# Moving start-up work between engines: the weight ReLU of images 2 and 3 to GpSimd, one PSUM evacuation to VectorE, and the variance and deviation of image 2 earlier

A Trainium2 kernel in raw Bass, reviewed for correctness before it was run.

## The reference

~~~python
import numpy as np
import jax
import jax.numpy as jnp
def _softmax(x, axis=-1):
    return jax.nn.softmax(x, axis=axis)
def _gelu(x):
    return jax.nn.gelu(x, approximate=True)
def _silu(x):
    return jax.nn.silu(x)
def _sigmoid(x):
    return jax.nn.sigmoid(x)
def _layernorm(x, axis=-1, eps=1e-05):
    m = jnp.mean(x, axis=axis, keepdims=True)
    v = jnp.var(x, axis=axis, keepdims=True)
    return (x - m) / jnp.sqrt(v + eps)
def _scatter_add(tgt, idx, src, axis=0):
    return tgt.at[idx].add(src)
def _segment_sum(src, seg, n):
    return jax.ops.segment_sum(src, seg, n)
kernel_name = 'mk_conv_preact_d1_conv_nchw512_r2_c320a2'
def setup_inputs(seed: int=0):
    np.random.seed(seed)
    _w = jnp.asarray
    def _rec_inputs():
        import jax
        import jax.numpy as jnp
        _gk = jax.random.key(seed)
        x = -9.26e-05 + 0.9999 * jax.random.normal(jax.random.fold_in(_gk, 1), (32, 256, 48, 48), jnp.float32)
        return x
    x = _rec_inputs()
    def _L0_conv_setup():
        import jax, jax.numpy as jnp
        import numpy as np
        K = 3
        M = 4
        key = jax.random.key(seed)
        ks = jax.random.split(key, 10)
        N, C, H, W = (32, 256, 48, 48)
        Cm = C // M
        P = 256
        sc = 0.05
        x = jax.random.normal(ks[0], (N, C, H, W), jnp.float32)
        Wc = jax.random.normal(ks[1], (Cm, C), jnp.float32) * sc
        bc = jax.random.normal(ks[2], (Cm,), jnp.float32) * sc
        Wkk = jax.random.normal(ks[3], (K * K,), jnp.float32) * sc
        bkk = jax.random.normal(ks[4], (K * K,), jnp.float32) * sc
        Wck = jax.random.normal(ks[5], (Cm, 2), jnp.float32) * sc
        bck = jax.random.normal(ks[6], (Cm,), jnp.float32) * sc
        b_ad = jax.random.normal(ks[7], (Cm,), jnp.float32) * sc
        Wf = jax.random.normal(ks[8], (P, Cm), jnp.float32) * sc
        bf = jax.random.normal(ks[9], (P,), jnp.float32) * sc
        return {'x': x, 'Wc': Wc, 'bc': bc, 'Wkk': Wkk, 'bkk': bkk, 'Wck': Wck, 'bck': bck, 'b_ad': b_ad, 'Wf': Wf, 'bf': bf}
    _L0_conv_all = _L0_conv_setup()
    _L0_conv_in = {k: v for k, v in _L0_conv_all.items() if k in ('Wc', 'bc', 'Wkk', 'bkk', 'Wck', 'bck', 'b_ad', 'Wf', 'bf')}
    del _L0_conv_all
    return {'x': x, 'L0_conv_Wc': _L0_conv_in['Wc'], 'L0_conv_bc': _L0_conv_in['bc'], 'L0_conv_Wkk': _L0_conv_in['Wkk'], 'L0_conv_bkk': _L0_conv_in['bkk'], 'L0_conv_Wck': _L0_conv_in['Wck'], 'L0_conv_bck': _L0_conv_in['bck'], 'L0_conv_b_ad': _L0_conv_in['b_ad'], 'L0_conv_Wf': _L0_conv_in['Wf'], 'L0_conv_bf': _L0_conv_in['bf']}
def reference(x, L0_conv_Wc, L0_conv_bc, L0_conv_Wkk, L0_conv_bkk, L0_conv_Wck, L0_conv_bck, L0_conv_b_ad, L0_conv_Wf, L0_conv_bf):
    import jax
    import jax.numpy as jnp
    def _L0_conv_ref(x, Wc, bc, Wkk, bkk, Wck, bck, b_ad, Wf, bf):
        import jax, jax.numpy as jnp
        import numpy as np
        K = 3
        M = 4
        N, C, H, W = x.shape
        Cm = Wc.shape[0]
        k = K
        pad = (k - 1) // 2
        f = jax.nn.relu(jnp.einsum('oc,nchw->nohw', Wc, x) + bc[None, :, None, None])
        gk1 = jax.nn.relu(jnp.mean(x, axis=(2, 3)) @ Wc.T + bc)
        g_kern = (gk1[:, :, None] * Wkk[None, None, :] + bkk[None, None, :]).reshape(N, Cm, k, k)
        xm = x.reshape(N, C, k, H // k, k, W // k).max(axis=(3, 5))
        sk = jax.nn.relu(jnp.einsum('oc,nckl->nokl', Wc, xm) + bc[None, :, None, None])
        gs = jnp.stack([g_kern, sk], axis=2)
        dynW = jax.nn.relu(jnp.einsum('oj,ncjkl->nockl', Wck, gs) + bck[None, :, None, None, None])
        def conv_one(fn, wn):
            return jax.lax.conv_general_dilated(fn[None], wn, window_strides=(1, 1), padding=[(pad, pad), (pad, pad)])[0]
        y = jax.vmap(conv_one)(f, dynW) + b_ad[None, :, None, None]
        out = jnp.einsum('oc,nchw->nohw', Wf, y) + bf[None, :, None, None]
        return out
    def _gn(v, G=32, eps=1e-05):
        B_, C_, H_, W_ = v.shape
        g = v.reshape(B_, G, C_ // G, H_, W_)
        m = jnp.mean(g, axis=(2, 3, 4), keepdims=True)
        s = jnp.var(g, axis=(2, 3, 4), keepdims=True)
        return ((g - m) / jnp.sqrt(s + eps)).reshape(v.shape)
    def _ln_c(v, eps=1e-06):
        m = jnp.mean(v, axis=1, keepdims=True)
        s = jnp.var(v, axis=1, keepdims=True)
        return (v - m) / jnp.sqrt(s + eps)
    def _ln_t(v, eps=1e-05):
        m = jnp.mean(v, axis=-1, keepdims=True)
        s = jnp.var(v, axis=-1, keepdims=True)
        return (v - m) / jnp.sqrt(s + eps)
    def _to_tokens(v):
        B_, C_, H_, W_ = v.shape
        return v.reshape(B_, C_, H_ * W_).transpose(0, 2, 1)
    def _from_tokens(t, like):
        B_, C_, H_, W_ = like.shape
        return t.transpose(0, 2, 1).reshape(B_, C_, H_, W_)
    x = x + _L0_conv_ref(_gn(x), L0_conv_Wc, L0_conv_bc, L0_conv_Wkk, L0_conv_bkk, L0_conv_Wck, L0_conv_bck, L0_conv_b_ad, L0_conv_Wf, L0_conv_bf)
    return x
_drawn_inputs = setup_inputs
def setup_inputs(seed=0):
    import zlib
    import numpy as np
    out = dict(_drawn_inputs(seed))
    spreads = {}
    factors = {'L0_conv_bc': 4.168,
     'L0_conv_Wkk': 64.0,
     'L0_conv_bkk': 8.0,
     'L0_conv_b_ad': 8.0,
     'L0_conv_bf': 4.329}
    for name, (base, spread) in spreads.items():
        noise = np.random.default_rng([zlib.crc32(name.encode()), seed]).standard_normal(out[name].shape)
        drawn = base * np.exp(spread * noise) if base else spread * noise
        out[name] = jnp.asarray(drawn.astype(out[name].dtype))
    for name, factor in factors.items():
        out[name] = (out[name] * factor).astype(out[name].dtype)
    return out
~~~

## The kernel before

This version passed the check below.

Parts that the change does not touch are left out, as marked.

~~~python
from contextlib import ExitStack
import numpy as np
import concourse.bass as bass
import concourse.mybir as mybir
from concourse.alu_op_type import AluOpType as ALU
ACT = mybir.ActivationFunctionType
F32 = mybir.dt.float32
F16 = mybir.dt.float16
BF16 = mybir.dt.bfloat16
I32 = mybir.dt.int32
AX = mybir.AxisListType
P = 128
HALVES = 2
SIDE = 48
PIX = SIDE * SIDE
C = P * HALVES
CM = 64
K = 3
TAPS = K * K
TERMS = 3
BLOCK = SIDE // K
GROUP = 8
EPS = 1e-5
HROWS = SIDE // 2
HPIX = HROWS * SIDE
CHUNKS = 3
CROWS = HROWS // CHUNKS
CPIX = CROWS * SIDE
MAIN_ROWS = 10
MAIN = MAIN_ROWS * SIDE
REST_ROWS = HROWS - 2 * MAIN_ROWS
REST = REST_ROWS * SIDE
STACK_ROWS = 2 * (REST_ROWS + 1)
LEFT = 2
PITCH = LEFT + SIDE + 2
RING = 7
AHEAD = 5
MEAN, NEG = TAPS, TAPS + 1
FEATS = TAPS + 2
SQ = FEATS
STATS = FEATS + 1
ROOM = 16
HPAD = HPIX + ROOM
XN_BOUND = 136.0
F16_SAFE = 30000.0
EXPONENT_BITS = 0x7F800000
BANK = 512
CONV_BANKS = (0, 1)
REST_BANK = 6
LAST_REST_BANK = 4
WARM = (11, 2, 9)
F_BANK = 2
STATS_BANK = 5
KK_AT = 16
SHARED_AT = 32
SHARED = 4
OUT_UNITS = ((0, 0, 6), (0, 1, 2), (0, 2, 2), (1, 0, SHARED), (1, 2, 6), (1, 1, 2))
AIDED = (3,)
ORDER = (1, 0, 2, 3, 4, 5)
PENULT_UNITS = ((0, 0, 6), (0, 1, 2), (0, 2, SHARED), (1, 0, 6), (1, 2, 2), (1, 1, 6))
PENULT_AIDED = (3, 5)
LAST_UNITS = ((0, 2, 2), (1, 2, SHARED), (0, 0, 0), (0, 1, 2), (1, 0, 6), (1, 1, SHARED))
LAST_AIDED = (2,)
EARLY = 3
SPLIT = (0, 1)
STRIPS = 6
STRIP = PIX // STRIPS
SUMS = 2
PIECE_AT = (0, 4, TAPS)
UNAIDED = 2
PIECES = ((0, MAIN, 0), (MAIN, MAIN, HPAD + REST), (2 * MAIN, REST, 2 * MAIN))
def count(images, add, per=1):
    return images * per + add
def wait(eng, sem, images, add=0, per=1):
    if count(images, add, per) > 0:
        eng.wait_ge(sem, count(images, add, per))
CONST_COLS = {
    "wc_t": HALVES * CM,
    "bc": 1,
    "kk": 2 * TAPS,
    "ck": 3 * CM,
    "bc_row": CM,
    "group_sum": CM,
    "neg_scale": 2,
    "ones": P,
    "wf_t": HALVES * P,
    "b_ad": 1,
    "bf": HALVES,
}
def build(nc, x, consts, out):
    N = x.shape[0]
    assert N > RING
    ctx = ExitStack()
    with ctx:
        def sb(name, shape, dt=F32):
            return ctx.enter_context(nc.sbuf_tensor(name, shape, dt))
        def sem(name):
            return ctx.enter_context(nc.semaphore(name))
        const = sb("const", [P, sum(CONST_COLS.values())])
        first = dict(zip(CONST_COLS, np.cumsum([0, *CONST_COLS.values()]).tolist()))
        def part(name):
            return const[:, first[name]:first[name] + CONST_COLS[name]]
        bcs, bads, bfs, bcr = (part(name) for name in ("bc", "b_ad", "bf", "bc_row"))
        gsum, neg_scale, ones = (part(name) for name in ("group_sum", "neg_scale", "ones"))
        wct = part("wc_t").rearrange("p (t o) -> p t o", t=HALVES)
# ... lines 106 to 112 left out
        X = sb("X", [P, RING * HALVES * 2 * HPAD + 2 * BLOCK * SIDE])
        spare = sb("spare", [P, 2])
        lone = sb("lone", [P, 2, 2 * MAIN])
        unused = sb("unused", [P, HALVES, 2, HPIX], BF16)
        feats = sb("feats", [P, 2, HALVES, STATS])
# ... lines 118 to 122 left out
        f_bias = sb("f_bias", [P, 2])
        dyn_a = sb("dyn_a", [P, TAPS, CM])
        wc_abs = dyn_a[:, 0:HALVES, :]
        dyn_b = sb("dyn_b", [P, TAPS, CM])
        dyn_hi = sb("dyn_hi", [P, 2, TAPS, CM], F16)
        dyn_lo = sb("dyn_lo", [P, 2, TAPS, CM], F16)
# ... lines 129 to 133 left out
        Y = sb("Y", [P, 2, HPIX])
# ... lines 135 to 137 left out
        ps = ctx.enter_context(nc.psum_tensor("ps", [P, 8, BANK], F32))
        pst = ps[:, STATS_BANK, :]
        const_in = sem("const_in")
        late_in = sem("late_in")
# ... lines 142 to 175 left out
        dyn_hi_ready = sem("dyn_hi_ready")
        dyn_relu = sem("dyn_relu")
        dyn_lo_ready = sem("dyn_lo_ready")
        f_mm = sem("f_mm")
        f_evac = sem("f_evac")
        flo_ready = sem("flo_ready")
        stacked = [sem(f"stacked_{b}") for b in range(RING)]
        main_mm = sem("main_mm")
        rest_mm = sem("rest_mm")
        y_main = sem("y_main")
        y_last = sem("y_last")
        y_rest = sem("y_rest")
# ... lines 188 to 193 left out
        DYN_STEPS, NORM_STEPS, UNITS = 4, 3, len(OUT_UNITS)
        PIECES_OF_SUMS, EARLY_STEPS = len(PIECE_AT) - 1, 3
# ... lines 196 to 225 left out
        def direct(n):
            order = ORDER if n < N - 2 else range(UNITS)
            return tuple(k for k in order if k not in aided(n))
        def results(n, k):
            return sum(len(direct(m)) for m in range(n)) + direct(n).index(k) + 1
# ... lines 231 to 246 left out
        def unit_psum(piece, bank):
            at = unit_at(bank)
            return ps[:, bank:bank + 2, at:at + PIECES[piece][1]]
        def unit_lone(n, k):
            return lone[:, evacuations(n, k) % 2, :].rearrange("p (b f) -> p b f", b=2)
        block = ctx.enter_context(nc.Block())
        @block.sync
        def _(sp):
# ... lines 255 to 272 left out
            def store_unit(n, k):
                t, piece, _ = units(n)[k]
                _, width, _ = PIECES[piece]
                at = (0, PIX - 2 * MAIN, 2 * MAIN)[piece]
                wait_result(n, k)
                sp.dma_start(od[n, :, t, at:at + 2 * width].rearrange("p (b f) -> p b f", b=2),
# ... lines 279 to 327 left out
            for b in range(RING):
                for t in range(HALVES):
                    more = {(N - 1) % RING: 2, (N - 2) % RING: 2 * t}.get(b, 0)
                    sp.wait_ge(stored[b][t], 16 * (len(range(b, N, RING)) + more))
        @block.gpsimd
        def _(pool):
            nc.gpsimd.memset(spare[:], 0.0).then_inc(pads_zero, 1)
            nc.gpsimd.memset(feats[:], 0.0).then_inc(pads_zero, 1)
            nc.gpsimd.memset(f_hi[:], 0.0).then_inc(pads_zero, 1)
            nc.gpsimd.memset(f_lo[:], 0.0).then_inc(pads_zero, 1)
            def kernel_weights():
                pool.wait_ge(const_in, 16)
                pool.wait_ge(late_in, 16)
                pool.wait_ge(bounds_ready, 1)
                nc.gpsimd.tensor_scalar(kk[:, 0, :], kk[:, 0, :], bnd[:, 5:6], None, ALU.mult) \
                    .then_inc(scale_step, 1)
                nc.gpsimd.tensor_scalar(ck[:], ck[:], bnd[:, 12:13], None, ALU.mult).then_inc(scale_step, 1)
                pool.wait_ge(scale_step, 2)
                nc.gpsimd.tensor_scalar(ck[:, 1, :], ck[:, 1, :], bnd[:, 5:6], None, ALU.mult) \
                    .then_inc(weights_ready, 1)
                w0, b0 = (ck[:, k:k + 1, :].to_broadcast([P, TAPS, CM]) for k in (0, 2))
                by_gain, by_one = (kk[:, k, :].unsqueeze(2).to_broadcast([P, TAPS, CM]) for k in range(2))
                nc.gpsimd.tensor_tensor(per_gain, w0, by_gain, ALU.mult).then_inc(early_const, 1)
                nc.gpsimd.tensor_tensor(beside, w0, by_one, ALU.mult).then_inc(scale_step, 1)
                pool.wait_ge(scale_step, 3)
                nc.gpsimd.tensor_tensor(beside, beside, b0, ALU.add).then_inc(early_const, 1)
            def output_weights():
                pool.wait_ge(bias_mm, 1)
                nc.gpsimd.tensor_scalar(wft[:], wft[:], bnd[:, 5:6], bnd[:, 13:14], ALU.mult, ALU.mult) \
                    .then_inc(out_weights, 1)
            def add_to_x(n, k, t, piece, bank):
                out = unit_out(n % RING, t, piece)
                pool.wait_ge(evacuated, evacuations(n, k))
                nc.gpsimd.tensor_tensor(out, out, unit_lone(n, k), ALU.add).then_inc(added, 1)
            def add_x(k, n):
                if inside(n) and k in aided(n):
                    pool.wait_ge(wcn_ready, count(min(n + 3, N - 1), 1))
                    add_to_x(n, k, *units(n)[k])
            def weight_sums(n):
                u, lap = n % RING, n // RING
                if not inside(n):
                    return
                m = n - SUMS
                pool.wait_ge(gains_ready, count(m, 1))
                wait(pool, dyn_lo_ready, n)
                w0 = ck[:, 0:1, :].to_broadcast([P, TAPS, CM])
                w1 = ck[:, 1:2, :].to_broadcast([P, TAPS, CM])
                b0 = ck[:, 2:3, :].to_broadcast([P, TAPS, CM])
                g = pool_g[:, n % 2, :].unsqueeze(2).to_broadcast([P, TAPS, CM])
                s = mean_act[:, n % 2, 0:TAPS].unsqueeze(2).to_broadcast([P, TAPS, CM])
                nc.gpsimd.tensor_tensor(dyn_a[:], w0, g, ALU.mult).then_inc(dyn_step, 1)
                nc.gpsimd.tensor_tensor(dyn_b[:], w1, s, ALU.mult).then_inc(dyn_step, 1)
                pool.wait_ge(dyn_step, count(m, 2, DYN_STEPS))
                nc.gpsimd.tensor_tensor(dyn_a[:], dyn_a[:], dyn_b[:], ALU.add).then_inc(dyn_step, 1)
                pool.wait_ge(dyn_step, count(m, 3, DYN_STEPS))
                nc.gpsimd.tensor_tensor(dyn_a[:], dyn_a[:], b0, ALU.add).then_inc(dyn_step, 1)
            def f_low(n):
                u, lap = n % RING, n // RING
                if inside(n):
                    pool.wait_ge(f_evac, count(n, 2, 2))
                    if n < SUMS:
                        pool.wait_ge(early_step, count(n, 1) * PIECES_OF_SUMS * EARLY_STEPS)
                    inner = (slice(None), n % 2, slice(1, 1 + HROWS), slice(LEFT, LEFT + SIDE))
                    nc.gpsimd.tensor_tensor(f_lo[inner], f32[:], f_hi[inner], ALU.subtract) \
                        .then_inc(flo_ready, 1)
            def weights_low(n):
                u, lap = n % RING, n // RING
                if inside(n):
                    pool.wait_ge(dyn_hi_ready, highs_done(n))
                    pool.wait_ge(dyn_relu, count(n, 1))
                    wait(pool, rest_mm, n, -1)
                    nc.gpsimd.tensor_tensor(dyn_lo[:, n % 2], dyn_b[:], dyn_hi[:, n % 2], ALU.subtract) \
                        .then_inc(dyn_lo_ready, 1)
            kernel_weights()
            for n in range(SUMS):
                f_low(n)
                weights_low(n)
                if n == 0:
                    output_weights()
            for i in range(1, N):
                add_x(3, i - 2)
                weight_sums(i + 1)
                weights_low(i + 1)
                f_low(i + 1)
            for n in (N - 2, N - 1):
                for k in aided(n):
                    add_x(k, n)
        @block.scalar
        def _(act):
            act.wait_ge(pads_zero, 1)
            nc.scalar.activation(spare[:, 1:2], spare[:, 0:1], ACT.Sqrt)
            def leave(n, k, t, piece, bank):
                wait(act, added, evacuations(n, k) - 2)
                act.wait_ge(out_mm, count(n, k + 1, UNITS))
                act.wait_ge(bias_known, HALVES)
                nc.scalar.activation(unit_lone(n, k), unit_psum(piece, bank), ACT.Identity,
                                     bias=out_bias[:, t:t + 1]).then_inc(evacuated, 1)
            def unit(k, n):
                if inside(n) and k in aided(n):
                    leave(n, k, *units(n)[k])
            def y_main_out(n):
                u, lap = n % RING, n // RING
                if inside(n):
                    act.wait_ge(main_mm, count(n, 1))
                    nc.scalar.activation(Y[:, n % 2, 0:2 * MAIN].rearrange("p (b f) -> p b f", b=2),
                                         ps[:, 0:2, 0:MAIN], ACT.Identity).then_inc(y_main, 1)
            def square_sum(t, n, ahead=0):
                u, lap = n % RING, n // RING
# ... lines 436 to 481 left out
            def output_bias():
                act.wait_ge(bias_mm, 1)
                for t in range(HALVES):
                    nc.scalar.activation(out_bias[:, t:t + 1], ps[:, REST_BANK + 1, t:t + 1], ACT.Identity,
                                         bias=bfs[:, t:t + 1]).then_inc(bias_known, 1)
            def deviation(n):
                u, lap = n % RING, n // RING
                if inside(n):
# ... lines 490 to 496 left out
                    act.wait_ge(maxima, count(n, 2 * HALVES, 2 * HALVES))
                    if n in SPLIT:
                        act.wait_ge(mean_kept, splits(n))
                    at = half(u, 0)
                    room = X[:, at:at + HALVES * 2 * HPAD].rearrange("p (t s f) -> p t s f", t=HALVES, s=2)
                    nc.scalar.activation(
                        room[:, :, :, HPIX:HPIX + FEATS],
                        feats[:, n % 2, :, 0:FEATS].unsqueeze(2).to_broadcast([P, HALVES, 2, FEATS]),
                        ACT.Identity, bias=neg_mean[:, n % 2, 0:1]).then_inc(feats_read, 1)
            def f_high(n):
                u, lap = n % RING, n // RING
                act.wait_ge(relu_ready, count(n, 1))
                wait(act, rest_mm, n, -1)
                if n == 0:
                    act.wait_ge(pads_zero, 4)
                act.wait_ge(f_mm, count(n, CHUNKS, CHUNKS))
                src = ps[:, F_BANK:F_BANK + CHUNKS, 0:CPIX].rearrange("p b (r w) -> p b r w", w=SIDE)
                rows = f_hi[:, n % 2, 1:1 + HROWS, LEFT:LEFT + SIDE]
                nc.scalar.activation(rows.rearrange("p (b r) w -> p b r w", b=CHUNKS), src, ACT.Relu,
                                     bias=f_bias[:, n % 2:n % 2 + 1]).then_inc(f_evac, 1)
            def f_full(n):
                src = ps[:, F_BANK:F_BANK + CHUNKS, 0:CPIX].rearrange("p b (r w) -> p b r w", w=SIDE)
                wait(act, flo_ready, n)
                nc.scalar.activation(f32[:].rearrange("p (b r) w -> p b r w", b=CHUNKS), src, ACT.Relu,
                                     bias=f_bias[:, n % 2:n % 2 + 1]).then_inc(f_evac, 1)
            def f_out(n):
                if inside(n):
                    f_high(n)
                    f_full(n)
            def weights_high(n):
                u, lap = n % RING, n // RING
                if inside(n):
                    act.wait_ge(dyn_step, count(n - SUMS, DYN_STEPS, DYN_STEPS))
                    wait(act, rest_mm, n, -1)
                    nc.scalar.activation(dyn_hi[:, n % 2], dyn_a[:], ACT.Relu).then_inc(dyn_hi_ready, 1)
                    nc.scalar.activation(dyn_b[:], dyn_a[:], ACT.Relu).then_inc(dyn_relu, 1)
            def early_high(n, piece):
                taps = slice(PIECE_AT[piece], PIECE_AT[piece + 1])
                act.wait_ge(early_step, count(n * PIECES_OF_SUMS + piece, EARLY_STEPS, EARLY_STEPS))
                nc.scalar.activation(dyn_hi[:, n % 2, taps, :], dyn_a[:, taps, :], ACT.Relu) \
                    .then_inc(dyn_hi_ready, 1)
            def early_relu(n):
                nc.scalar.activation(dyn_b[:], dyn_a[:], ACT.Relu).then_inc(dyn_relu, 1)
            copy_kk()
            own_mean(0)
            own_squares(0)
            spread_square(0)
            keep_mean(0)
            deviation(0)
            own_mean(1)
            own_squares(1)
            features(0)
            output_bias()
            f_high(0)
            early_high(0, 0)
            f_full(0)
            early_high(0, 1)
            early_relu(0)
            channel_mean(0, 2)
            spread_square(1)
            keep_mean(1)
            deviation(1)
            channel_mean(1, 2)
            y_main_out(0)
            square_sum(0, 2)
            features(1)
            f_high(1)
            early_high(1, 0)
            f_full(1)
            early_high(1, 1)
            early_relu(1)
            square_sum(1, 2)
            channel_mean(0, 3)
            deviation(2)
            features(2)
            channel_mean(1, 3)
            channel_mean(0, 4, 2)
            f_out(2)
            y_main_out(1)
            weights_high(2)
            square_sum(0, 3, 1)
            square_sum(1, 3)
            deviation(3)
            features(3)
            channel_mean(1, 4)
            channel_mean(0, 5, 2)
            channel_mean(1, 5, 2)
            f_out(3)
            y_main_out(2)
            weights_high(3)
            square_sum(0, 4, 1)
            square_sum(1, 4, 1)
            for i in range(EARLY, N):
                deviation(i + 1)
                features(i + 1)
                square_sum(0, i + 2)
                square_sum(1, i + 2)
                channel_mean(0, i + 3)
                f_out(i + 1)
                if i == N - 1:
                    unit(3, i - 1)
                y_main_out(i)
                weights_high(i + 1)
                if i < N - 1:
                    unit(3, i - 1)
                channel_mean(1, i + 3)
            unit(5, N - 2)
            unit(2, N - 1)
        @block.vector
        def _(dve):
            done = [0]
            def link(ins):
                done[0] += 1
                ins.then_inc(setup_dve, 1)
                dve.wait_ge(setup_dve, done[0])
            def pow2_below(col):
                c = bnd[:, col:col + 1].bitcast(I32)
                link(nc.vector.tensor_scalar(c, c, EXPONENT_BITS, None, ALU.bitwise_and))
            def magnitudes():
                dve.wait_ge(const_in, 16)
                link(nc.vector.scalar_tensor_tensor(out=wc_abs, in0=wct[:], scalar=-1.0, in1=wct[:],
                                                    op0=ALU.mult, op1=ALU.max))
                link(nc.vector.scalar_tensor_tensor(out=bc_abs[:], in0=bcr[:], scalar=-1.0, in1=bcr[:],
                                                    op0=ALU.mult, op1=ALU.max))
                link(nc.vector.tensor_reduce(bnd[:, 6:8], kk[:], AX.X, ALU.max, apply_absolute_value=True))
                link(nc.vector.tensor_reduce(bnd[:, 8:11], ck[:], AX.X, ALU.max, apply_absolute_value=True))
            def f_bounds():
                dve.wait_ge(bound_mm, 1)
                link(nc.vector.scalar_tensor_tensor(out=f_bound[:], in0=ps[:, 0, 0:CM], scalar=XN_BOUND, in1=bc_abs[:],
                                                    op0=ALU.mult, op1=ALU.add))
                link(nc.vector.tensor_reduce(bnd[:, 2:3], f_bound[:], AX.X, ALU.max))
                link(nc.vector.tensor_scalar(bnd[:, 3:4], bnd[:, 2:3], 1e-20, 1.0 / F16_SAFE, ALU.max, ALU.mult))
                link(nc.vector.reciprocal(bnd[:, 4:5], bnd[:, 3:4]))
                pow2_below(4)
                link(nc.vector.reciprocal(bnd[:, 5:6], bnd[:, 4:5]))
                link(nc.vector.tensor_scalar(wct[:], wct[:], bnd[:, 4:5], None, ALU.mult))
                link(nc.vector.tensor_scalar(bcs[:], bcs[:], bnd[:, 4:5], None, ALU.mult))
            def weight_bounds():
                bound = bnd[:, 11:12]
# ... lines 636 to 639 left out
                link(nc.vector.scalar_tensor_tensor(out=bound, in0=bnd[:, 2:3], scalar=bnd[:, 9:10],
                                                    in1=bound, op0=ALU.mult, op1=ALU.add))
                link(nc.vector.tensor_scalar(bound, bound, 1e-20, 1.0 / F16_SAFE, ALU.max, ALU.mult))
                link(nc.vector.reciprocal(bnd[:, 12:13], bound))
                pow2_below(12)
# ... lines 645 to 655 left out
            def gains(n):
                u, lap = n % RING, n // RING
                if inside(n):
# ... lines 659 to 663 left out
                    wait(dve, dyn_step, n - SUMS - 2, 2, DYN_STEPS)
                    proj = ps[:, F_BANK + CHUNKS - 1, CPIX:CPIX + FEATS]
                    nc.vector.tensor_scalar(f_bias[:, n % 2:n % 2 + 1], proj[:, NEG:NEG + 1], bcs[:], None,
                                            ALU.add)
                    nc.vector.tensor_scalar(mean_act[:, n % 2], proj[:, 0:TAPS + 1], bcs[:], 0.0,
                                            ALU.add, ALU.max).then_inc(relu_ready, 1)
                    if n < SUMS:
                        return
# ... lines 672 to 676 left out
            def early_sums(n, piece):
# ... lines 678 to 685 left out
                s = mean_act[:, n % 2, taps].unsqueeze(2).to_broadcast(shape)
                a, b = dyn_a[:, taps, :], dyn_b[:, taps, :]
                nc.vector.tensor_tensor(b, w1, s, ALU.mult).then_inc(early_step, 1)
                nc.vector.scalar_tensor_tensor(out=a, in0=per_gain[:, taps, :],
# ... lines 690 to 700 left out
                    nc.vector.bn_stats(strips[:, STRIPS // 2 * s + k, :],
                                       pixels(n, 1)[:, s, STRIP * k:STRIP * (k + 1)]).then_inc(strip_ready, 1)
                if s == 1:
                    dve.wait_ge(strip_ready, STRIPS * splits(n))
                    nc.vector.bn_aggr(own[:, splits(n) - 1, 1, :], strips[:]).then_inc(own_ready, 1)
            def begin_maxima(t, n):
                if n == 0:
                    dve.wait_ge(pads_zero, 2)
                wait(dve, feats_read, n, -1)
                wait_loaded(dve, n % RING, n // RING, t)
            def outer_maxima(t, n):
                u = n % RING
                if inside(n):
                    begin_maxima(t, n)
                    rows, at = BLOCK * SIDE, half(u, t)
                    pitch = HPAD + HPIX - rows
                    nc.vector.tensor_reduce(
                        feats[:, n % 2, t, 0:4 * K].rearrange("p (k l) -> p k l", k=2)[:, :, 0:K],
                        X[:, at:at + 2 * pitch].rearrange("p (k f) -> p k f", k=2)[:, :, 0:rows]
                        .rearrange("p k (h l w) -> p k l h w", h=BLOCK, l=K),
                        AX.XY, ALU.max).then_inc(maxima, 1)
            def middle_maxima(t, n):
                u = n % RING
                if inside(n):
                    begin_maxima(t, n)
                    rows, at = BLOCK // 2 * SIDE, half(u, t) + BLOCK * SIDE
                    pitch = HPAD - BLOCK * SIDE
                    nc.vector.tensor_reduce(
                        feats[:, n % 2, t, K:2 * K],
                        X[:, at:at + 2 * pitch].rearrange("p (k f) -> p k f", k=2)[:, :, 0:rows]
                        .rearrange("p k (h l w) -> p l k h w", h=BLOCK // 2, l=K),
                        AX.XYZ, ALU.max).then_inc(maxima, 1)
            def maximum(t, n):
                outer_maxima(t, n)
                middle_maxima(t, n)
            def y_rest_out(n):
                u, lap = n % RING, n // RING
                if inside(n):
                    dve.wait_ge(rest_mm, count(n, 1))
                    both = ps[:, rest_bank(n):rest_bank(n) + 2, 0:REST].rearrange("p q f -> p f q")
                    nc.vector.tensor_reduce(Y[:, n % 2, 2 * MAIN:HPIX], both, AX.X, ALU.add).then_inc(y_rest, 1)
            def variance(n):
                u, lap = n % RING, n // RING
                if inside(n):
                    dve.wait_ge(stats_mm, squares_known(n))
                    nc.vector.tensor_scalar(norm[:, n % 2, 0:1], pst[:, 1:2], pst[:, 3:4], EPS,
                                            ALU.add, ALU.add).then_inc(var_ready, 1)
            def normalise(n):
                u, lap = n % RING, n // RING
                if inside(n):
                    dve.wait_ge(std_ready, count(n, 1))
                    var, std, r0, e, half = (norm[:, n % 2, q:q + 1] for q in range(5))
                    nc.vector.reciprocal(r0, std).then_inc(norm_step, 1)
                    dve.wait_ge(norm_step, count(n, 1, NORM_STEPS))
                    nc.vector.tensor_scalar(e, var, r0, r0, ALU.mult, ALU.mult).then_inc(norm_step, 1)
                    dve.wait_ge(norm_step, count(n, 2, NORM_STEPS))
                    nc.vector.tensor_scalar(half, e, -0.5, 1.5, ALU.mult, ALU.add).then_inc(norm_step, 1)
                    dve.wait_ge(norm_step, count(n, 3, NORM_STEPS))
                    wait(dve, f_mm, n, -CHUNKS, CHUNKS)
                    nc.vector.tensor_scalar(wcn_t[:, n % 2], wct[:], r0, half, ALU.mult, ALU.mult) \
                        .then_inc(wcn_ready, 1)
            def negate_mean(n):
                u, lap = n % RING, n // RING
                if inside(n):
                    dve.wait_ge(stats_mm, means_known(n))
                    if n >= 2 and n - 2 not in SPLIT:
                        dve.wait_ge(squares, halves_done(n - 2, 1))
                    wait(dve, feats_read, n, -1)
                    nc.vector.scalar_tensor_tensor(out=neg_mean[:, n % 2], in0=pst[:, 0:1].to_broadcast([P, 2]),
                                                   scalar=pst[:, 2:3], in1=neg_scale[:],
                                                   op0=ALU.add, op1=ALU.mult).then_inc(neg_ready, 1)
            magnitudes()
            f_bounds()
            weight_bounds()
            strip_stats(0, 0)
            strip_stats(0, 1)
            middle_maxima(0, 0)
            negate_mean(0)
            middle_maxima(1, 0)
            variance(0)
            normalise(0)
            outer_maxima(0, 0)
            outer_maxima(1, 0)
            strip_stats(1, 0)
            gains(0)
            for piece in range(PIECES_OF_SUMS):
                early_sums(0, piece)
            strip_stats(1, 1)
            middle_maxima(0, 1)
            negate_mean(1)
            middle_maxima(1, 1)
            variance(1)
            normalise(1)
            outer_maxima(0, 1)
            negate_mean(2)
            outer_maxima(1, 1)
            middle_maxima(0, 2)
            gains(1)
            for piece in range(PIECES_OF_SUMS):
                early_sums(1, piece)
            y_rest_out(0)
            outer_maxima(0, 2)
            middle_maxima(1, 2)
            outer_maxima(1, 2)
            for i in range(1, N - 1):
                if i > 1:
                    middle_maxima(1, i + 1)
                variance(i + 1)
                if i >= EARLY:
                    negate_mean(i + 2)
                normalise(i + 1)
                unit(1, i - 1)
                middle_maxima(0, i + 2)
                gains(i + 1)
                unit(0, i - 1)
                outer_maxima(0, i + 2)
                if i < EARLY:
                    negate_mean(i + 2)
                outer_maxima(1, i + 2)
                y_rest_out(i)
                unit(2, i - 1)
                unit(3, i - 1)
                unit(4, i - 1)
                unit(5, i - 1)
            for k in range(UNITS):
                unit(k, N - 2)
            y_rest_out(N - 1)
            for k in range(UNITS):
                unit(k, N - 1)
        @block.tensor
        def _(pe):
            def setup():
                pe.wait_ge(const_in, 16)
                pe.wait_ge(setup_dve, 1)
                for t in range(HALVES):
                    mm = nc.tensor.matmul(ps[:, 0, 0:CM], ones[:], wc_abs[:, t, :],
                                          start=(t == 0), stop=(t == HALVES - 1))
                mm.then_inc(bound_mm, 1)
                idle_products(WARM[0])
            def bias_products():
                pe.wait_ge(late_in, 16)
                for t in range(HALVES):
                    mm = nc.tensor.matmul(ps[:, REST_BANK + 1, t:t + 1], wft[0:CM, t, :], bads[0:CM, :],
                                          start=True, stop=True)
                mm.then_inc(bias_mm, 1)
            def last_term(n):
                return TERMS - 1 if n > 0 else 1
            def conv_main(term, n):
                u, lap = n % RING, n // RING
                if not inside(n):
                    return
                if term == 0:
                    pe.wait_ge(f_evac, count(n, 1, 2))
                    pe.wait_ge(dyn_hi_ready, highs_done(n, 0))
                    wait(pe, y_main, n)
                else:
                    pe.wait_ge(dyn_lo_ready if term == 1 else flo_ready, count(n, 1))
                w, f = ((dyn_hi, f_hi), (dyn_lo, f_hi), (dyn_hi, f_lo))[term]
                for tap in range(TAPS):
# ... lines 860 to 862 left out
                    for q, h in ((0, 0), (1, 1), (0, 1), (1, 0)):
                        lanes = slice(CM * q, CM * (q + 1))
                        r = REST_ROWS * q + MAIN_ROWS * h + dy
                        mm = nc.tensor.matmul(
                            ps[CM * h:CM * (h + 1), CONV_BANKS[q], 0:MAIN],
                            w[lanes, n % 2, tap, :],
                            f[lanes, n % 2, r:r + MAIN_ROWS, LEFT - 1 + dx:LEFT - 1 + dx + SIDE],
                            start=(term == 0 and tap == 0), stop=(term == last_term(n) and tap == TAPS - 1))
                if term == last_term(n):
                    mm.then_inc(main_mm, 1)
            def idle_products(times):
                if times:
                    pe.wait_ge(pads_zero, 3)
                for _ in range(times):
                    nc.tensor.matmul(ps[0:CM // 2, CONV_BANKS[1], 0:MAIN], f_hi[:, 0, 0, 0:CM // 2],
                                     f_hi[:, 0, 2:2 + MAIN_ROWS, 0:SIDE], start=True, stop=True)
            def conv_rest(n):
                u, lap = n % RING, n // RING
                if not inside(n):
                    return
                pe.wait_ge(dyn_lo_ready, count(n, 1))
# ... lines 884 to 897 left out
                )
                for k in range(max(len(products) for products in tiles)):
                    for q, h in ((0, 0), (1, 1), (0, 1), (1, 0)):
                        if k >= len(tiles[q]):
# ... lines 902 to 906 left out
                        mm = nc.tensor.matmul(
                            ps[CM * h:CM * (h + 1), rest_bank(n) + q, 0:REST],
                            w[lanes, n % 2, taps[h], :],
                            f[lanes, n % 2, r:r + REST_ROWS, LEFT - 1 + dx:LEFT - 1 + dx + SIDE],
# ... lines 911 to 918 left out
            def project_chunk(n, c):
# ... lines 920 to 926 left out
                for t in range(HALVES):
                    for h in range(2):
                        at = half(u, t) + HPAD * h + CPIX * c
                        mm = nc.tensor.matmul(ps[CM * h:CM * (h + 1), F_BANK + c, 0:width],
                                              wcn_t[:, n % 2, t, :], X[:, at:at + width],
                                              start=(t == 0), stop=(t == HALVES - 1))
# ... lines 933 to 944 left out
            def project_features(n):
                pe.wait_ge(feats_read, count(n, 1))
                for t in range(HALVES):
                    for h in range(2):
                        at = half(n, t) + HPAD * h + HPIX
                        mm = nc.tensor.matmul(ps[CM * h:CM * (h + 1), F_BANK + CHUNKS - 1, CPIX:CPIX + FEATS],
                                              wcn_t[:, n % 2, t, :], X[:, at:at + FEATS],
                                              start=(t == 0), stop=(t == HALVES - 1))
                mm.then_inc(feats_mm, 1)
            def product(n, k, t, piece, bank):
                at, width, _ = PIECES[piece]
                col = unit_at(bank)
                for q, h in ((0, 0), (1, 1), (0, 1), (1, 0)):
                    lanes, rows = (slice(CM * tile, CM * (tile + 1)) for tile in (q, h))
                    mm = nc.tensor.matmul(ps[rows, bank + q, col:col + width], wft[lanes, t, rows],
                                          Y[lanes, n % 2, at:at + width],
                                          start=True, stop=True)
                mm.then_inc(out_mm, 1)
            def unit(k, n):
                if not inside(n):
                    return
                f_left = count(min(n + 2, N - 1), 2, 2)
                if k == 0:
                    pe.wait_ge(y_main, count(n, 1))
                    if n == 0:
                        pe.wait_ge(out_weights, 1)
# ... lines 971 to 989 left out
            def unit_penult(k):
                n = N - 2
                if k == 0:
                    pe.wait_ge(y_main, count(n, 1))
                    wait_left(pe, n - 1, 4)
                if k == 1:
# ... lines 996 to 1007 left out
            def unit_last(k):
# ... lines 1009 to 1011 left out
                if k == 2:
                    pe.wait_ge(y_main, N)
                if k == 3:
                    wait_left(pe, N - 1, 0)
# ... lines 1016 to 1034 left out
            def group_squares(n):
# ... lines 1036 to 1039 left out
                for lanes in (slice(0, CM), slice(CM, P)):
                    mm = nc.tensor.matmul(pst[lanes, 1:4:2], gsum[lanes, :], feats[lanes, (n + 1) % 2, :, SQ],
                                          start=True, stop=n not in SPLIT)
                    if n in SPLIT:
                        mm = nc.tensor.matmul(pst[lanes, 1:4:2], gsum[lanes, :], own[lanes, splits(n) - 1, :, 1],
# ... lines 1045 to 1065 left out
            idle_products(WARM[2])
            project_early(0, lambda: None)
            project_features(0)
            bias_products()
# ... lines 1070 to 1107 left out
def kernel(x, L0_conv_Wc, L0_conv_bc, L0_conv_Wkk, L0_conv_bkk, L0_conv_Wck, L0_conv_bck,
# ... lines 1109 to 1136 left out
    args = [nc.dram_tensor(k, a.shape, mybir.dt.from_np(a.dtype), kind="ExternalInput").ap()
            for k, a in arrays.items()]
    out = nc.dram_tensor("out", (n, C, PIX), F32, kind="ExternalOutput").ap()
# ... lines 1140 to 1143 left out
~~~

## The change

The change relieves ScalarE while the pipeline fills. For images 2 and 3 the fp32 ReLU of the dynamic weights moves to GpSimd, which already built those weights, and for image 2 the main convolution result leaves PSUM through a VectorE copy instead of an activation. VectorE computes the variance of image 2 one reduction earlier, and ScalarE takes its square root before the next channel mean, so that normalisation and projection of image 2 can start sooner. The semaphores `dyn_relu` and `y_main` keep one increment per image, so their waiters are unchanged.

~~~diff
--- before.py
+++ after.py
@@ -66,8 +66,10 @@
 STRIPS = 6
 STRIP = PIX // STRIPS
 SUMS = 2
 PIECE_AT = (0, 4, TAPS)
+DVE_MAIN = (2,)
+POOL_RELU = (2, 3)
 UNAIDED = 2
 PIECES = ((0, MAIN, 0), (MAIN, MAIN, HPAD + REST), (2 * MAIN, REST, 2 * MAIN))
 def count(images, add, per=1):
     return images * per + add
@@ -392,8 +394,10 @@
                         .then_inc(flo_ready, 1)
             def weights_low(n):
                 u, lap = n % RING, n // RING
                 if inside(n):
+                    if n in POOL_RELU:
+                        nc.gpsimd.tensor_scalar(dyn_b[:], dyn_a[:], 0.0, None, ALU.max).then_inc(dyn_relu, 1)
                     pool.wait_ge(dyn_hi_ready, highs_done(n))
                     pool.wait_ge(dyn_relu, count(n, 1))
                     wait(pool, rest_mm, n, -1)
                     nc.gpsimd.tensor_tensor(dyn_lo[:, n % 2], dyn_b[:], dyn_hi[:, n % 2], ALU.subtract) \
@@ -528,9 +532,10 @@
                 if inside(n):
                     act.wait_ge(dyn_step, count(n - SUMS, DYN_STEPS, DYN_STEPS))
                     wait(act, rest_mm, n, -1)
                     nc.scalar.activation(dyn_hi[:, n % 2], dyn_a[:], ACT.Relu).then_inc(dyn_hi_ready, 1)
-                    nc.scalar.activation(dyn_b[:], dyn_a[:], ACT.Relu).then_inc(dyn_relu, 1)
+                    if n not in POOL_RELU:
+                        nc.scalar.activation(dyn_b[:], dyn_a[:], ACT.Relu).then_inc(dyn_relu, 1)
             def early_high(n, piece):
                 taps = slice(PIECE_AT[piece], PIECE_AT[piece + 1])
                 act.wait_ge(early_step, count(n * PIECES_OF_SUMS + piece, EARLY_STEPS, EARLY_STEPS))
                 nc.scalar.activation(dyn_hi[:, n % 2, taps, :], dyn_a[:, taps, :], ACT.Relu) \
@@ -565,10 +570,10 @@
             f_full(1)
             early_high(1, 1)
             early_relu(1)
             square_sum(1, 2)
+            deviation(2)
             channel_mean(0, 3)
-            deviation(2)
             features(2)
             channel_mean(1, 3)
             channel_mean(0, 4, 2)
             f_out(2)
@@ -581,9 +586,8 @@
             channel_mean(1, 4)
             channel_mean(0, 5, 2)
             channel_mean(1, 5, 2)
             f_out(3)
-            y_main_out(2)
             weights_high(3)
             square_sum(0, 4, 1)
             square_sum(1, 4, 1)
             for i in range(EARLY, N):
@@ -732,8 +736,12 @@
                         AX.XYZ, ALU.max).then_inc(maxima, 1)
             def maximum(t, n):
                 outer_maxima(t, n)
                 middle_maxima(t, n)
+            def y_main_out(n):
+                dve.wait_ge(main_mm, count(n, 1))
+                nc.vector.tensor_copy(Y[:, n % 2, 0:2 * MAIN].rearrange("p (b f) -> p b f", b=2),
+                                      ps[:, 0:2, 0:MAIN]).then_inc(y_main, 1)
             def y_rest_out(n):
                 u, lap = n % RING, n // RING
                 if inside(n):
                     dve.wait_ge(rest_mm, count(n, 1))
@@ -800,13 +808,14 @@
                 early_sums(1, piece)
             y_rest_out(0)
             outer_maxima(0, 2)
             middle_maxima(1, 2)
+            variance(2)
             outer_maxima(1, 2)
             for i in range(1, N - 1):
                 if i > 1:
                     middle_maxima(1, i + 1)
-                variance(i + 1)
+                    variance(i + 1)
                 if i >= EARLY:
                     negate_mean(i + 2)
                 normalise(i + 1)
                 unit(1, i - 1)
@@ -817,8 +826,10 @@
                 if i < EARLY:
                     negate_mean(i + 2)
                 outer_maxima(1, i + 2)
                 y_rest_out(i)
+                if i in DVE_MAIN:
+                    y_main_out(i)
                 unit(2, i - 1)
                 unit(3, i - 1)
                 unit(4, i - 1)
                 unit(5, i - 1)
~~~

## The check

The check is the build for the chip, then a run in the instruction-level simulator with its race detector on. The run must end, and the outputs must be finite and agree with the reference within bounds. The ways it can end:

A. it passes
B. a data race: two accesses to the same memory (SBUF, PSUM or DRAM) that nothing orders, a PSUM bank conflict among them
C. a semaphore race: a wait that different increments can meet, or an increment or clear that is not ordered with a wait and can change what the wait sees
D. deadlock or hang: instructions wait on each other for ever, whether the build finds the cycle, the simulator stops, or the run times out
E. NaN or inf turns up in an output or on the way
F. wrong values: finite, but they differ from the reference by more than the check allows
G. a read of memory that was never written or still holds another tile's data, or an access out of bounds
H. the build refuses the kernel: no space, an operand or instruction that the hardware rules do not allow, or a check of the builder such as low-precision accumulation
I. the chip stops the program with an error

## The review, before the run

**GpSimd ReLU, `dyn_a` (least trusted).** For n = 2 and 3, `weight_sums(n)` ends with `nc.gpsimd.tensor_tensor(dyn_a[:], dyn_a[:], b0, ALU.add).then_inc(dyn_step, 1)`. The next GpSimd instruction is the new `nc.gpsimd.tensor_scalar(dyn_b[:], dyn_a[:], 0.0, None, ALU.max)`.

- No wait stands between the two. The waits on `dyn_hi_ready` and `dyn_relu` come after the ReLU.
- For n = 2 (m = 0), the last wait passed is `pool.wait_ge(dyn_step, count(m, 3, DYN_STEPS))`, which is `dyn_step >= 3`. It proves step 3, not the add of `b0`, which raises it to 4. For n = 3 the proof stops at 7 where 8 is needed.
- ScalarE, reading the same `dyn_a`, does wait for 4 and 8: `act.wait_ge(dyn_step, count(n - SUMS, DYN_STEPS, DYN_STEPS))`. The moved ReLU used to sit behind that wait.
- The file waits for each visible GpSimd read of GpSimd's own result: `dyn_step` 2 and 3 here, `scale_step` 2 and 3 in `kernel_weights`. It never relies on queue order.

The GPSIMD Engine Reference page of the Trainium skill says consecutive Pool instructions are no barrier between cores, and that completion gates only what waits on the semaphore. Here each core rereads its own partitions, so silicon may give the right value. A detector that orders accesses by semaphores still sees a write and a read of `dyn_a` with nothing between.

**`dyn_b`.** Step 3 read it, and the wait for `dyn_step` 3 covers that. `weights_low(n-1)` read it, and `wait(pool, dyn_lo_ready, n)` covers that. The subtract after the ReLU waits for `dyn_relu`. Safe.

**`dyn_a` reuse.** `weight_sums(n+1)` waits for `dyn_lo_ready`, which follows both readers. Safe.

**`dyn_relu` with two incrementers.** ScalarE gives 1 and 2, GpSimd 3 and 4, then ScalarE again. GpSimd reaches its third increment only after waiting for 2. ScalarE's fifth needs the `dyn_step` of image 4, issued after GpSimd saw 4. Ordered.

**`y_main` with two incrementers.** PE starts `conv_main(2)` only at `y_main >= 2`, and VectorE copies at `main_mm >= 3`. `conv_main(3)` waits for `y_main >= 3`, and ScalarE's next increment waits for `main_mm >= 4`. The chain is total.

**Banks 0 and 1, and `Y`.** `conv_main(3)` cannot write the banks before the VectorE copy increments `y_main`. The copy has the activation's shapes, [128, 2, 480] in fp32. The guard for `Y` slot 0 is still `main_mm`, resting on PE order as before.

**Lost ordering on ScalarE.** Without `y_main_out(2)`, `f_high(4)` still waits for `rest_mm >= 3` and the `f_mm` of image 4. `weights_high` keeps its own `rest_mm` wait.

**Deadlock.** `y_main_out(2)` comes after `y_rest_out(2)` and before units 2 to 5 of image 1. It blocks only if PE needs one of those evacuations before `main_mm` reaches 3. PE's trip order is not shown, but ScalarE's steady loop takes `y_main_out(i)` before `unit(3, i - 1)`, which fits the convolution first.

`variance(2)` needs the squares of image 2. ScalarE issues `square_sum(1, 2)` just before `deviation(2)`, so the square root waits on nothing behind itself. `outer_maxima(1, 2)` is needed by `features(2)`, which has its own `maxima` wait. The loop skips `variance(2)` at i = 1, so it runs once.

**Norm slot 0.** Its readers for image 0 finished under `norm_step` and `std_ready`.

**Numerics.** A maximum with 0.0 in fp32 equals the former ReLU. The `tensor_scalar` form is used elsewhere on GpSimd.

A 0.16, B 0.75, C 0.02, D 0.04, E 0.005, F 0.01, G 0.005, H 0.01, I 0.00

Forecast: B

## The result

The version failed with a data race.

~~~text
RaceCondition: Single-core race (core 0)
READ(dyn_a) without proper synchronization with prior op WRITE(dyn_a) which is Pool instruction #24, but this READ is only synchronized with Pool instructions through #23.
Prior Instruction I-612 :  PL TensorTensor wait:S[dyn_step]>=3 out=[dt.float32@dyn_a_set:[[576, 128], [1, 576]]] in=[dt.float32@dyn_a_set:[[576, 128], [1, 576]], dt.float32@const_set+275:[[856, 128], [0, 9], [1, 64]]] op=AluOpType.add  update:S[dyn_step]++1
Current Instruction I-613 :  PL TensorScalarPtr out=[dt.float32@dyn_b_set:[[576, 128], [1, 576]]] in=[dt.float32@dyn_a_set:[[576, 128], [1, 576]], 0] op0=AluOpType.max reverse0=False op1=AluOpType.bypass reverse1=False apply_transpose=False is_tensor_scalar_addr=False is_scalar_tensor_tensor=False is_tensor_tensor_scan=False negate_second_output=False  update:S[dyn_relu]++1
~~~

## The repair

A later version passed the same check. Against the failing version:

~~~diff
--- before.py
+++ after.py
@@ -390,18 +390,19 @@
                     if n < SUMS:
                         pool.wait_ge(early_step, count(n, 1) * PIECES_OF_SUMS * EARLY_STEPS)
                     inner = (slice(None), n % 2, slice(1, 1 + HROWS), slice(LEFT, LEFT + SIDE))
                     nc.gpsimd.tensor_tensor(f_lo[inner], f32[:], f_hi[inner], ALU.subtract) \
                         .then_inc(flo_ready, 1)
             def weights_low(n):
                 u, lap = n % RING, n // RING
                 if inside(n):
                     if n in POOL_RELU:
+                        pool.wait_ge(dyn_step, count(n - SUMS, DYN_STEPS, DYN_STEPS))
                         nc.gpsimd.tensor_scalar(dyn_b[:], dyn_a[:], 0.0, None, ALU.max).then_inc(dyn_relu, 1)
                     pool.wait_ge(dyn_hi_ready, highs_done(n))
                     pool.wait_ge(dyn_relu, count(n, 1))
                     wait(pool, rest_mm, n, -1)
                     nc.gpsimd.tensor_tensor(dyn_lo[:, n % 2], dyn_b[:], dyn_hi[:, n % 2], ALU.subtract) \
                         .then_inc(dyn_lo_ready, 1)
             kernel_weights()
             for n in range(SUMS):
                 f_low(n)
~~~

## Why

The fault is the new GpSimd ReLU in `weights_low`:

`nc.gpsimd.tensor_scalar(dyn_b[:], dyn_a[:], 0.0, None, ALU.max).then_inc(dyn_relu, 1)`

It reads `dyn_a` with no wait directly in front of it. Its producer is the last instruction of `weight_sums`:

`nc.gpsimd.tensor_tensor(dyn_a[:], dyn_a[:], b0, ALU.add).then_inc(dyn_step, 1)`

In the steady loop `weight_sums(i + 1)` is followed directly by `weights_low(i + 1)`, so the two instructions are neighbours in GpSimd's stream.

**The arithmetic.** `count(images, add, per)` is `images * per + add`, and `DYN_STEPS` is 4. Image 2 comes in trip i = 1, with m = n - SUMS = 0.

- The two products raise `dyn_step` to 2.
- The first add waits for 2 and raises it to 3.
- The add of `b0` waits for 3 and raises it to 4.
- The ReLU is issued next, while the highest value GpSimd has waited for is 3.

A wait for 3 proves that the first add has finished. It says nothing of the add of `b0`, which still has to write `dyn_a`.

The message shows this pair. I-612 carries `wait:S[dyn_step]>=3`, an add, and `update:S[dyn_step]++1`. I-613 carries no wait at all, reads `dyn_a`, writes `dyn_b` and updates `dyn_relu`. The checker calls I-612 Pool instruction #24 and finds the read ordered only through #23. That fits the wait for 3, which covers the instruction before I-612. Program order on one engine did not count as ordering for this detector.

The old code had no such gap. The ReLU was a ScalarE activation behind `act.wait_ge(dyn_step, count(n - SUMS, DYN_STEPS, DYN_STEPS))`. The move took the instruction to GpSimd and left that wait on ScalarE, where the `dyn_hi` activation still uses it. The waits that follow the ReLU in `weights_low` come too late to order its read of `dyn_a`.

By the same arithmetic image 3 has the same gap: 7 is proven where 8 is needed. The message names only the first case.

**The repair.** It adds one line before the ReLU: `pool.wait_ge(dyn_step, count(n - SUMS, DYN_STEPS, DYN_STEPS))`. The value is 4 for image 2 and 8 for image 3, which is the completion of the add of `b0` in each case. This cures the missing order; it does not hide it, because the read now starts only after the producing write has signalled. The increment it waits for stands earlier in the same stream, so the wait adds no cycle.

The repair touches nothing else. The VectorE `y_main_out`, the `variance(2)` and `deviation(2)` moves, and the two engines that increment `dyn_relu` and `y_main` stayed as they were. The later version passed with them, so they played no part in the failure.

The evidence does not settle whether the unrepaired version would also have given wrong values. The message reports an ordering fault only.

## On a chip

Nothing shown settles whether a chip would go wrong here. The GPSIMD Engine Reference page of the Trainium skill reports stale reads when a Pool instruction reads partitions that a different core wrote in the preceding one, whereas here, by the code, both instructions cover the same partitions, so each core rereads its own. That page also says that completion gates what waits on the semaphore and does not hold back the next Pool instruction, and that a core starts the next instruction as soon as it finishes its share of the one before. It does not say whether the writes of that share have landed by then, so harm is neither shown nor ruled out.

## The review in hindsight

The review forecast the right letter and named the exact pair of instructions. The deciding step was the count "It proves step 3, not the add of `b0`, which raises it to 4", set beside the ScalarE wait for 4 and 8 that the ReLU used to sit behind. The tool's `wait:S[dyn_step]>=3` on the write and the absence of any wait on the read confirm it.

The observation that the kernel before waits, through `scale_step` and `dyn_step`, where GpSimd reads what it has just written was sound support. It showed that same-engine order could not be taken for granted in this kernel.

The other places cleared by reasoning, such as `y_main`, the two incrementers of `dyn_relu` and the early `variance(2)`, stayed unchanged in the version that passed. The deadlock question was left partly open because the PE order was not visible, and it was given a matching small chance. No real flaw stands out.

## What to carry to other kernels

When an instruction moves to another engine, list every wait it stood behind on the old engine and check that each one its operands need is covered on the new engine at the new place. Moving work onto the engine that produces its input does not remove the need for a wait: this detector refused two neighbouring GpSimd instructions with a write and a read of one buffer. For a chained counter, work out the value that the last producer brings it to and compare it with the highest value the reader's engine has waited for, because a wait in front of the producer cannot prove the producer's own write.
